# A change to a kernel

A Trainium2 kernel in raw Bass. Each change is traced through the code before it is run; then its result is given, and at the end why.

## The inputs

From the reference program:

~~~python
kernel_name = 'mk_gnn_preln_d4_gnn_r8_96d3c5'
~~~

The reference program's inputs, by name, type and shape:

~~~text
x: float32 [12500, 64]
src: int32 [200000]
dst: int32 [200000]
edge_attr_3: float32 [200000, 3]
L0_gnn_W: float32 [8, 64, 64]
L0_gnn_root: float32 [64, 64]
L0_gnn_gamma: float32 [64]
L0_gnn_beta: float32 [64]
L1_gnn_W_l: float32 [64, 64]
L1_gnn_W_r: float32 [64, 64]
L1_gnn_att: float32 [64]
L1_gnn_bias: float32 [64]
L2_gnn_W0: float32 [64, 64]
L2_gnn_b0: float32 [64]
L2_gnn_W1: float32 [64, 64]
L2_gnn_b1: float32 [64]
L2_gnn_W2: float32 [64, 64]
L2_gnn_b2: float32 [64]
L3_gnn_W: float32 [64, 128]
L3_gnn_b: float32 [64]
~~~

## The kernel

This version passes the check below. Parts that the changes do not touch are left out, as marked.

~~~python
import concourse.bass as bass
from concourse import mybir
from contextlib import ExitStack
def gnn_stack_kernel(
    nc, x, src, dst, edge_attr, W0, root, gamma, beta, W_l, W_r, att, bias1,
    gW0, gb0, gW1, gb1, gW2, gb2, W3, b3, out,
):
    fp32 = mybir.dt.float32
    bf16 = mybir.dt.bfloat16
    fp32r = mybir.dt.float32r
    i32 = mybir.dt.int32
    u8 = mybir.dt.uint8
# ... lines 13 to 15 left out
    P = 128
    N, F = x.shape
    E = src.shape[0]
    D = edge_attr.shape[1]
    KS = W0.shape[0]
    T = (N + P - 1) // P
    TF = N // P
    NR = N - TF * P
    J = 4
    S = 8
    SD = 4
    GE = J * P
    NG = -(-E // (GE * S)) * S
    IT = NG // S
    NB = -(-NG * J // P)
    CH = NB * P
# ... lines 32 to 34 left out
    BG = 28
    BC = BG * J
    NBLK = NG // BG
    TG = 7
    NT = T // TG
    TS = 2 * TG
    NS = T // TS
    assert NBLK * BG == NG and NBLK % 2 == 0 and 2 * BG % S == 0 and BG > 2 * S
    assert TS * NS == T and NT % 2 == 0 and KS == 2 ** D and D == 3 and 2 * F == P
    ID = 35
    DC = ID * S * J
    DB = ID * S // (2 * BG)
    SB = 41
    S0 = 1
    NX = 1
    NY = 13
    TWIN = 2
    MANY = 2048
    QT = 4
    QC = QT * P
    NQ = 13
    QROWS = P * T
    UB = 7
    NU = T // UB
    UC = UB * QC
# ... lines 60 to 65 stand in the diff
    LI = SI + NQ * QI
    NSC = 2 * (NBLK // 2 - S0) + NX + NBLK
    DP = NSC * SB + NY
    FAR = 1 << 24
    JR, JS = 16, 64
    assert DB * 2 * BG == ID * S and DC == DP and LI == IT and NU * UB == T and NU % 2 == 0 and BG <= SB <= 2 * BG
    assert MANY <= TWIN * DC and MANY <= 2048 and MANY + P * DC <= E and (NQ * QROWS + JR) * QC < 2 ** 27 and JR * QC == P * JS and NQ * QROWS % JR == 0 and 2 * UC == 4 * 2 * TG * P and NU == 2 * NP and S * GE >= MANY and P % F == 0
# ... lines 73 to 79 stand in the diff
    dense = nc.dram_tensor("dense", ((NQ * QROWS + JR) * QC, 1), u8).ap()
    dense_rows = dense[0:NQ * QROWS * QC, :].rearrange("(q p x) o -> p q (x o)", q=NQ, p=P)
    bounds_dram = nc.dram_tensor("bounds_dram", (NB * P // J * 2,), i32).ap()
    ctx = ExitStack()
    with ctx:
        def sb(name, shape, dt=fp32):
            return ctx.enter_context(nc.sbuf_tensor(name, shape, dt))
        def pb(name, cols):
            return ctx.enter_context(nc.psum_tensor(name, [P, cols], fp32))
        def sem(name):
            return ctx.enter_context(nc.semaphore(name))
        X = sb("X", [P, T * F])
        A = sb("A", [P, T * F])
        RC = T * F + F
        AC = T * F + T * 3 * F // 2 + RC
        with nc.sbuf_tensor("arena", [P, AC], fp32) as arena:
            H = arena[:, 0:T * F]
            Q = arena[:, T * F:AC - RC].bitcast(bf16)
            R = arena[:, AC - RC:AC]
# ... lines 99 to 108 left out
        Xv, Hv, Av, Rv = (a[:, 0:T * F].rearrange("p (t f) -> p t f", f=F) for a in (X, H, A, R))
        srci = sb("srci", [P, max(CH, (NBLK + 1) * BC)], i32)
        dstf = sb("dstf", [P, CH])
# ... lines 112 to 118 stand in the diff
        ones = sb("ones", [P, P])
        iota_row = sb("iota_row", [P, P])
        tile_base = sb("tile_base", [P, T])
        node_no = sb("node_no", [P, T])
        pad_mask = sb("pad_mask", [P, 1])
        spare_no = sb("spare_no", [P, 1])
# ... lines 125 to 134 stand in the diff
        att_col = sb("att_col", [P, 1])
        bias_cols = sb("bias_cols", [F, 3])
        bias_cur = sb("bias_cur", [F, 1])
# ... lines 138 to 150 left out
        raw_dst = A[:, 0:NB * P].bitcast(i32).rearrange("p (b e) -> p b e", b=NB)
        raw_src = A[:, NB * P:2 * NB * P].bitcast(i32).rearrange("p (b e) -> p b e", b=NB)
        rawf_dst = A[:, 2 * NB * P:3 * NB * P].rearrange("p (b e) -> p b e", b=NB)
# ... lines 154 to 170 stand in the diff
        o = SD * GE
        neg = Q32[:, o:o + GE]
        sT = Q32[:, o + GE:o + 3 * GE]
# ... lines 174 to 187 left out
        in_tile = stage[:, 0:DC].bitcast(i32)
        marks = stage[:, 0:2 * GE].bitcast(bf16).rearrange("p (w k j n) -> p w k j n", w=2, k=2, j=J)
        floor = sb("floor", [P, 1])
# ... lines 191 to 203 stand in the diff
        xr_lo = sb("xr_lo", [P, 2 * F], fp32r)
        SV = 4
        panel = [a[:, h * UC // 4:(h + 1) * UC // 4].bitcast(u8) for a in (stage, hT, arena_panels) for h in range(2)]
        panel += [early[:, :].bitcast(u8)]
        row_part = sb("row_part", [P, F])
        psAB = pb("psAB", 2048)
        psA, psB = psAB[:, 0:1024], psAB[:, 1024:2048]
        psCD = pb("psCD", 1024)
# ... lines 212 to 218 stand in the diff
        loaded_params = sem("loaded_params")
        raw_clear = sem("raw_clear")
        pool_const = sem("pool_const")
# ... lines 222 to 225 left out
        set_e = sem("set_e")
# ... lines 227 to 257 left out
        panel_turned = [sem(f"panel_turned{w}") for w in range(2)]
        panel_used = [sem(f"panel_used{w}") for w in range(2)]
        dense_moved = sem("dense_moved")
        dense_folded = sem("dense_folded")
        dense_added = sem("dense_added")
        marks_ready = sem("marks_ready")
        marks_used = sem("marks_used")
        most_read = sem("most_read")
# ... lines 266 to 270 left out
        table_rows = sem("table_rows")
        table_ready = sem("table_ready")
        staged = sem("staged")
        prod_t = sem("prod_t")
# ... lines 275 to 278 left out
        list_ready = sem("list_ready")
        block_copied = sem("block_copied")
        gathered = [sem(f"gathered{s}") for s in range(S)]
# ... lines 282 to 293 stand in the diff
        xr_ready = sem("xr_ready")
        s_ready = sem("s_ready")
        sT_ready = sem("sT_ready")
# ... lines 297 to 311 left out
        block = ctx.enter_context(nc.Block())
        SPLINE, GAT, GCN, SAGE = 0, 1, 2, 5
# ... lines 314 to 320 left out
        def wait_apart(eng, register, semaphore, target):
            eng.reg_mov(register, target)
            eng.wait_ge(loaded_edges, 16 * 9)
            eng.wait_ge(semaphore, register)
        def group_bounds(eng, i, regs):
            eng.load(regs, bounds[0:1, bass.ds(i * 2 * S, 2 * S)])
        def tiles(eng, regs, s):
            lo = eng.snap(regs[2 * s], min_val=0, max_val=T - 1)
            hi = eng.snap(regs[2 * s + 1], min_val=1, max_val=T)
            return eng.Fori(lo, hi)
# ... lines 331 to 337 left out
        def registers(eng, name, n):
            regs = [eng.alloc_register(f"{name}{k}") for k in range(n)]
            for r in regs:
                eng.reg_mov(r, 0)
            return regs
        def shift(eng, regs, value):
            for k in range(len(regs) - 1, 0, -1):
                eng.reg_mov(regs[k], regs[k - 1])
            eng.reg_mov(regs[0], value)
        def ring(v, back, slots, stride, width=None):
            return bass.ds(((v + (slots - back) % slots) & (slots - 1)) * stride, width or stride)
        def this_visit(eng, visit):
            return eng.snap(visit, min_val=1, max_val=NG * T + LAG)
        LAG = 4
# ... lines 352 to 354 left out
        def _(sp):
# ... lines 356 to 375 left out
            for k in range(TWIN + 1):
                for n, lst in enumerate((dst, src)[:1 if k == TWIN else 2]):
                    rows, at = (P, MANY) if k == TWIN else (P - k, k * DC)
                    sp.dma_start(lists[2 * k + n][0:rows, :],
                                 lst[at:at + rows * DC].rearrange("(p c) -> p c", c=DC)).then_inc(lists_loaded, 16)
            def dst_pass():
                with sp.Fori(0, IT) as i:
                    for s in range(S):
                        sp.wait_ge(bc_free[s % SD], i * (S // SD) + (s // SD + 1))
# ... lines 385 to 392 stand in the diff
                         zeros[:, 0:JS]).then_inc(zeroed, 16)
            for q in range(NQ):
                for u in range(NU // 2):
                    sp.dma_start(dense_rows[:, q, u * 2 * UC:(u + 1) * 2 * UC], zeros).then_inc(zeroed, 16)
            sp.wait_ge(table_rows, 2)
            rows = gat_tab.rearrange("(t p) (a f) -> p t a f", p=P, a=2)
            for a in range(2):
                sp.dma_start(rows[:, :, a, :], Av).then_inc(table_ready, 16)
# ... lines 401 to 408 left out
            turned, need = registers(sp, "sp_turned", 2)
# ... lines 410 to 430 left out
        def _(pool):
# ... lines 432 to 442 left out
            nc.gpsimd.memset(hT[:, 0:(TWIN - 1) * P], 0.0).then_inc(pool_step, 1)
            pool.wait_ge(pool_step, 6)
# ... lines 445 to 451 stand in the diff
            def copy_cells(cell, times, half, block):
                pool.reg_add(pool_cells_copied, pool_cells_copied, 2)
                at = slice(half * SB, (half + 1) * SB)
                nc.gpsimd.tensor_copy(cell_block[:, at], cell[:, bass.ds(block * SB, SB)]).then_inc(cells_copied, 1)
                nc.gpsimd.tensor_copy(count_block[:, at], times[:, bass.ds(block * SB, SB)]).then_inc(cells_copied, 1)
            def scatter(c):
                pool.reg_add(pool_cells, pool_cells, 16)
                pool.wait_ge(loaded_edges, 16 * 9)
                pool.wait_ge(cells_copied, pool_cells_copied)
                pool.wait_ge(scattered, pool_cells)
                nc.gpsimd.indirect_dma_start(
                    out=dense, out_offset=bass.IndirectOffsetOnAxis(ap=cell_block[:, c:c + 1], axis=0),
                    in_=count_block[:, c:c + 1], in_offset=None, compute_op=ALU.add,
                ).then_inc(scattered, 16)
            def edge_loop(table, dest, first, last, cells=None):
                block0 = cells[2] if cells else 0
                with pool.Fori(first, last) as i:
                    for h in range(2):
                        for k in range(BG):
                            s = (h * BG + k) % S
                            if k == S:
                                copy_block(1 - h, i * 2 + (h + 1))
                                if cells:
                                    copy_cells(cells[0], cells[1], (block0 + h + 1) % 2, i * 2 + (block0 + h + 1))
                            pool.reg_add(pool_count, pool_uses, (h * BG + k) // S + 1)
                            if s >= LAG:
                                pool.reg_add(pool_count, pool_count, pool_early)
                            pool.wait_ge(loaded_edges, 16 * 9)
                            pool.wait_ge(block_copied, pool_copied)
                            pool.wait_ge(slot_free[s], pool_count)
                            lo, hi = k * SB // BG, (k + 1) * SB // BG
                            for j in range(J):
                                c = h * BC + k * J + j
                                nc.gpsimd.indirect_dma_start(
                                    out=dest[:, s, j, :], out_offset=None, in_=table,
                                    in_offset=bass.IndirectOffsetOnAxis(ap=idx_block[:, c:c + 1], axis=0),
                                ).then_inc(gathered[s], 16)
# ... lines 489 to 499 stand in the diff
            pool.wait_ge(cells_copied, 2)
            nc.gpsimd.indirect_dma_start(
# ... lines 502 to 508 stand in the diff
                for k in range(SB):
# ... lines 510 to 516 stand in the diff
            for k in range(NY):
                scatter(NSC % 2 * SB + k)
# ... lines 519 to 529 stand in the diff
        def _(act):
            def bc(v, n=F):
# ... lines 532 to 539 stand in the diff
            for k, w in enumerate((gW0, gW1, gW2)):
                act.dma_start(w_gcn[:, k * F:(k + 1) * F], w).then_inc(loaded_params, 16)
            act.dma_start(w3_raw[:, :], W3).then_inc(loaded_params, 16)
            for k, v in enumerate((gb0, gb1)):
                act.dma_start(bias_cols[:, k + 1:k + 2], v.rearrange("(f a) -> f a", a=1)).then_inc(loaded_params, 16)
            for a in range(2):
                act.dma_start(att_col[a * F:(a + 1) * F, :], att.rearrange("(f a) -> f a", a=1)).then_inc(loaded_params, 16)
# ... lines 547 to 558 left out
            def stage_tiles(parts, first, func=ACT.Copy):
                K = sum(p.shape[2] for p in parts)
                with act.Fori(0, NT // 2) as i:
                    for w in range(2):
                        to = stage[:, w * TG * P:w * TG * P + TG * K].rearrange("p (t k) -> p t k", k=K)
                        act.wait_ge(prod_t, i * 2 + (first + w + 1))
                        at = 0
                        for part in parts:
                            k = part.shape[2]
# ... lines 568 to 591 stand in the diff
            node_step(A[:, :], H[:, :], ACT.Square)
            node_step(bn[:, 3 * F:4 * F], bn[:, 3 * F:4 * F], ACT.Sqrt)
# ... lines 594 to 662 left out
        def _(pe):
# ... lines 664 to 668 left out
            for n, (rows, k) in enumerate(jobs):
                if n >= 2:
                    pe.wait_ge(set_e, n - 1)
                nc.tensor.transpose(psA[:, (n % 2) * 512:(n % 2) * 512 + P], rows, ident[:, :]).then_inc(set_t, 1)
            nc.tensor.transpose(psB[0:NB, 0:P], cmm[:, 0:NB], ident[:, :]).then_inc(set_t, 1)
# ... lines 674 to 679 stand in the diff
                b = min(a + 512, DC)
                ins = nc.tensor.matmul(psAB[:, a:b], shift_by[0], work[0][:, a:b], start=True, stop=True)
            ins.then_inc(twins_shifted, 1)
            pe.wait_ge(twins_known, 2)
            nc.tensor.matmul(psC[:, 0:4], ones[:, :], bn[:, 0:4], start=True, stop=True).then_inc(twins_shifted, 1)
            pe_count = pe.alloc_register("pe_count")
            def product(K, weights, NW, first, parts=1, staged_before=None):
                with pe.Fori(0, NT // 2) as i:
                    for w in range(2):
                        wait_apart(pe, pe_count, staged, i * (2 * parts) + (staged_before + (w + 1) * parts))
                        for k in range(TG):
                            at = w * TG * P + k * K
                            ins = nc.tensor.transpose(ps_turned[w][0:K, k * P:(k + 1) * P], stage[:, at:at + K], ident[:, :])
                        ins.then_inc(prod_t, 1)
                    for w in range(2):
                        pe.wait_ge(prod_te, i * 2 + (first + w + 1))
                        for k in range(TG):
                            at = w * TG * P + k * P
                            ins = nc.tensor.matmul(ps_product[w][:, k * NW:(k + 1) * NW], hT[0:K, at:at + P], weights,
                                                   start=True, stop=True)
                        ins.then_inc(prod_m, 1)
            regs = [pe.alloc_register(f"pe_bound{k}") for k in range(2 * S)]
# ... lines 702 to 735 stand in the diff
                nc.tensor.matmul(psC[:, 0:F], ones[:, :], bn[:, n * F:(n + 1) * F], start=True, stop=True).then_inc(bn_sum, 1)
            product(F, w_gat[:, :], 2 * F, G_GAT, staged_before=NT)
            pe.reg_mov(visit, 0)
# ... lines 739 to 742 left out
            def gat_visit(s):
# ... lines 744 to 750 left out
                for j in range(J):
                    ins = nc.tensor.transpose(psC[:, j * P:(j + 1) * P], pr[:, j * P:(j + 1) * P], ident[:, :])
# ... lines 753 to 768 left out
                for j in range(J):
                    o = pe.snap(slots[3], min_val=0, max_val=(S - 1) * J * P)
                    ins = nc.tensor.matmul(psD[:, 0:F], prT[:, j * P:(j + 1) * P], gath[:, bass.ds(o + j * P, F)],
                                           start=(j == 0), stop=(j == J - 1))
                ins.then_inc(att_sum, 1)
            def count_sources(i, s):
                pe.wait_ge(marks_ready, i * S + (s + 1))
                if s == 0:
                    pe.wait_ge(most_read, i + 1)
                for j in range(J):
                    ins = nc.tensor.matmul(psE[:, 0:P], marks[:, s % 2, 0, j, :], marks[:, s % 2, 1, j, :],
                                           start=(s == 0 and j == 0), stop=(s == S - 1 and j == J - 1))
                ins.then_inc(marks_used, 1)
            pe.wait_ge(visits_init, 2)
            for first, last, counted in ((0, ID, True), (ID, IT, False)):
                with pe.Fori(first, last) as i:
                    group_bounds(pe, i, regs)
# ... lines 786 to 792 stand in the diff
                gat_visit(0)
            pe.wait_ge(over_known, 1)
            nc.tensor.matmul(psC[:, 0:4], ones[:, :], over[:, :], start=True, stop=True).then_inc(over_summed, 1)
            pe.reg_mov(visit, 0)
# ... lines 797 to 803 stand in the diff
                    pe.reg_add(visit, visit, 1)
                    v = this_visit(pe, visit)
                    pe.wait_ge(oh16_ready, visit)
                    for j in range(J):
                        ins = nc.tensor.matmul(psAB[:, ring(v, 0, SV, 512, 2 * F)],
                                               oT[:, (s % SV) * GE + j * P:(s % SV) * GE + (j + 1) * P], gath_sum[:, s, j, :],
                                               start=(j == 0), stop=(j == J - 1))
                    ins.then_inc(sum16_ready, 1)
            def dense_unit(u):
# ... lines 813 to 819 left out
                for k in range(UB):
                    ins = nc.tensor.matmul(psC, arena_r[:, (u * UB + k) * 2 * F:(u * UB + k + 1) * 2 * F], counts[w][:, k * QC:(k + 1) * QC],
# ... lines 822 to 871 left out
        def _(dve):
            chain = [0]
            def link(ins):
                chain[0] += 1
                ins.then_inc(link_sem, 1)
                dve.wait_ge(link_sem, chain[0])
# ... lines 878 to 888 left out
            V.tensor_reduce(cmm[:, NB:2 * NB], rawf_dst, AX, ALU.max).then_inc(rows_float, 1)
            for n in range((2 + D) * NB):
                b = n % NB
                ps = psA[:, (n % 2) * 512:(n % 2) * 512 + P]
                at = slice(b * P, (b + 1) * P)
                dve.wait_ge(set_t, n + 1)
                if n < NB:
                    V.tensor_copy(dstf[:, at], ps).then_inc(set_e, 1)
                elif n < 2 * NB:
# ... lines 898 to 908 stand in the diff
            V.tensor_reduce(bf[:, :, 0], psB[0:NB, 0:P].rearrange("b (g j) -> b g j", j=J), AX, ALU.min)
            link(V.tensor_reduce(bf[:, :, 1], psB[0:NB, 512:512 + P].rearrange("b (g j) -> b g j", j=J), AX, ALU.max))
# ... lines 911 to 915 left out
            dve.wait_ge(set_t, (2 + D) * NB + 3)
# ... lines 917 to 922 left out
            V.tensor_scalar(pad_mask[:, :], node_no[:, T - 1:T], float(N), None, ALU.is_lt)
            link(V.memset(cnt[:, :], 0.0))
# ... lines 925 to 931 stand in the diff
                asked[0] += 1
                ins.then_inc(node_vec, 1)
                dve.wait_ge(node_act, asked[0])
            def layernorm_relu(rows=Hv):
# ... lines 936 to 941 left out
                return V.scalar_tensor_tensor(rows, Rv, 0.0, over_features(s2[:, :]), ALU.max, ALU.mult)
            regs = [dve.alloc_register(f"dve_bound{k}") for k in range(2 * S)]
            visit = dve.alloc_register("dve_visit")
# ... lines 945 to 952 stand in the diff
            link(V.engine_nop())
            dve.wait_ge(lists_loaded, 16 * (2 * TWIN + 1))
# ... lines 955 to 976 left out
            link(V.scalar_tensor_tensor(work[0], ints[3], spare_no[:, 0:1], work[4], ALU.subtract, ALU.mult))
            V.tensor_scalar(ints[1], work[2], float(NQ * QROWS), None, ALU.add)
# ... lines 979 to 1038 stand in the diff
                        dve.wait_ge(prod_t, i * 2 + (first + w + 3))
                        V.tensor_copy(hT[0:K, w * TG * P:(w + 1) * TG * P], ps_turned[w][0:K, 0:TG * P]).then_inc(prod_te, 1)
                    for w in range(2):
                        dve.wait_ge(prod_m, i * 2 + (first + w + 1))
# ... lines 1043 to 1079 left out
            def gat_out(tiles, ps):
                ps = ps[:, 0:TG * 2 * F].rearrange("p (t a f) -> p t a f", a=2, f=F)
# ... lines 1082 to 1092 left out
            link(V.tensor_tensor(Hv, Hv, over_tiles(vec(ATT)), ALU.mult))
            V.memset(den[:, :], 1.0)
            link(V.tensor_reduce(mx[:, :], Hv, AX, ALU.add))
# ... lines 1096 to 1102 stand in the diff
            V.memset(pr, 0.0)
            V.memset(decay[:, :], 1.0)
            V.memset(row_sum[:, :], 0.0)
            V.tensor_scalar(oT.rearrange("p (a n) -> p a n", n=P), iota_row[:, :].unsqueeze(1).to_broadcast([P, 4 * J, P]),
                            0.0, None, ALU.mult)
            for semaphore in (s_ready, sT_ready, e_ready, p_ready, neg_ready, att_sum):
                V.engine_nop().then_inc(semaphore, 1)
            V.engine_nop().then_inc(visits_init, 1)
# ... lines 1111 to 1354 left out
~~~

## The check

Each version is built for the chip and then run in the instruction-level simulator with its race detector on. The run must end, and the outputs must be finite and agree with the reference within bounds. A version can fail by a data race, a semaphore race, a deadlock, NaN or inf, wrong values, a read of memory that it has not written, or a refusal by the build. The simulator fills memory that was never written with NaN and refuses most reads of bytes that still belong to an earlier tile.

## Change 1, to the kernel above

~~~diff
--- before.py
+++ after.py
@@ -60,6 +60,10 @@
     NP = 7
     CAP = 120
     LEAD = 8
+    RS = 4
+    TC = KS * F
+    MC = F + 2
+    SR = 8
     AT = 5 * QC
     SI = ID + 1
     QI = 1
@@ -73,7 +77,7 @@
     BIG = 1.0e30
     EPS = 1e-5
     SLOPE = 0.2
-    spline_tab = nc.dram_tensor("spline_tab", (T * P, F), fp32).ap()
+    spline_tab = nc.dram_tensor("spline_tab", (T * P, KS * F), fp32).ap()
     gat_tab = nc.dram_tensor("gat_tab", (T * P, 2 * F), fp32).ap()
     sum_tab = nc.dram_tensor("sum_tab", (T * P, 2 * F), fp32).ap()
     dst_rows = nc.dram_tensor("dst_rows", (CH * P,), fp32).ap()
@@ -112,7 +116,6 @@
         idx_block = sb("idx_block", [P, 2 * BC], i32)
         gath = sb("gath", [P, S * J * P])
         bounds = sb("bounds", [1, NB * P // J * 2], i32)
-        gath_spline = gath[:, :].rearrange("p (s j c) -> p s j c", s=S, j=J)[:, :, :, 0:F]
         gath_gat = gath[:, :].rearrange("p (s j c) -> p s j c", s=S, j=J)
         gath_sum = gath[:, :].bitcast(fp32r).rearrange("p (s j c) -> p s j c", s=S, j=J)
         ident = sb("ident", [P, P])
@@ -125,10 +128,11 @@
         vecs = sb("vecs", [P, 8 * F])
         GAM, BET, ATT, B1, GB, B3 = 0, 1, 2, 3, 4, 7
         early = sb("early", [P, UC // 4])
-        w_spline, bn = early[:, 0:4 * F], early[:, 4 * F:8 * F]
-        w3_raw, w_gat = early[0:F, 8 * F:10 * F], early[0:F, 10 * F:12 * F]
-        w_root = early[0:F, 12 * F:13 * F]
-        assert KS // 2 == 4 and 13 * F <= UC // 4
+        w_terms, bn = early[0:F, 0:8 * F], early[:, 8 * F:12 * F]
+        w3_raw = early[0:F, 12 * F:14 * F]
+        assert KS == 8 and 14 * F <= UC // 4
+        w_root = sb("w_root", [F, F])
+        w_gat = sb("w_gat", [F, 2 * F])
         w_gcn = sb("w_gcn", [F, 3 * F])
         w_cur = sb("w_cur", [F, F])
         w3 = sb("w3", [2 * F, F])
@@ -154,17 +158,23 @@
         raw_att = R[:, 0:NB * P * D].rearrange("p (b e) -> p b e", b=NB)
         rawf_src = H[:, 0:NB * P].rearrange("p (b e) -> p b e", b=NB)
         wmin = H[:, NB * P:2 * NB * P].rearrange("p (b e) -> p b e", b=NB)
-        hat = Q[:, 0:NG * J * D * 4].bitcast(fp32).rearrange("p (c d w) -> p c d w", d=D, w=2)
-        z = R[:, 0:2 * J * KS * F].rearrange("p (w j c) -> p w j c", w=2, j=J)
-        o = 2 * J * KS * F
-        zt = R[:, o:o + GE]
-        o += GE
-        hat2 = R[:, o:o + 4 * J].rearrange("p (j a b) -> p j a b", a=2, b=2)
-        o += 12 * J
+        frac = Q[:, :].bitcast(fp32)[:, 0:NG * J * D]
+        frac3 = frac.rearrange("p (c d) -> p c d", d=D)
+        o = NG * J * D
+        turned_rows = [Q[:, :].bitcast(fp32)[0:F, o + w * TG * P:o + (w + 1) * TG * P] for w in range(2)]
+        edge_rows = [gath[:, k * J * TC:(k + 1) * J * TC] for k in range(2)]
+        edge_rows += [Q[:, :].bitcast(fp32)[:, o:o + J * TC], R[:, 0:J * TC]]
+        edge_rows = [a.rearrange("p (j c) -> p j c", j=J) for a in edge_rows]
+        assert len(edge_rows) == RS and o + J * TC <= T * 3 * F // 2 and 2 * J * TC <= S * J * P and 2 * TG * P <= J * TC
+        made = R[:, 0:SR * TC].rearrange("p (t c) -> p t c", c=TC)
+        mixed = R[:, J * TC + 4 * J * MC:J * TC + 4 * J * MC + J * TC // 2].rearrange("p (j c) -> p j c", j=J)
+        message = R[:, J * TC:J * TC + 4 * J * MC].rearrange("p (w j c) -> p w j c", w=4, j=J)
+        assert J * TC + 4 * J * MC + J * TC // 2 <= 4 * DC and SR * TC <= RC
+        o = 4 * DC
         cell_a, times_a = R[:, o:o + DC].bitcast(i32), R[:, o + DC:o + DC + DC // 4].bitcast(u8)
         lists = [A[:, k * DC:(k + 1) * DC].bitcast(i32) for k in range(2 * TWIN + 1)]
         work = [R[:, k * DC:(k + 1) * DC] for k in range(4)] + [hT[:, (TWIN - 1) * P:(TWIN - 1) * P + DC]]
-        assert 4  * DC <= o and o + DC + DC // 2 <= RC and (2 * TWIN + 1) * DC <= T * F and 2 * (NBLK - 2 * S0) // 2 * SB + SB <= DC
+        assert o + DC + DC // 2 <= RC and (2 * TWIN + 1) * DC <= T * F and 2 * (NBLK - 2 * S0) // 2 * SB + SB <= DC
         shift_by = [hT[:, k * P:(k + 1) * P] for k in range(TWIN - 1)]
         Q32 = Q[:, :].bitcast(fp32)
         dst_bc = Q32[:, 0:SD * GE].rearrange("p (s e) -> p s e", s=SD)
@@ -191,13 +201,9 @@
         neg_max = sb("neg_max", [P, 1])
         diff = sb("diff", [P, 1])
         gmax = sb("gmax", [P, 1])
-        edge_count = sb("edge_count", [P, 4])
         decay = sb("decay", [P, 4])
         row_sum = sb("row_sum", [P, 4])
-        ones_r = sb("ones_r", [P, 2], fp32r)
         one_hot = sb("one_hot", [P, 4 * GE], fp32r)
-        oh32r = one_hot[:, 0:GE].rearrange("p (j n) -> p j n", j=J)
-        oh32 = one_hot[:, 0:GE].bitcast(fp32).rearrange("p (j n) -> p j n", j=J)
         oT = one_hot[:, :]
         oT32 = one_hot[:, :].bitcast(fp32)
         xr_hi = sb("xr_hi", [P, 2 * F], fp32r)
@@ -212,7 +218,7 @@
         psC, psD = psCD[:, 0:512], psCD[:, 512:1024]
         psE = pb("psE", 1024)
         row_sums = psAB[:, :].rearrange("p (w c) -> p w c", w=SV)
-        hat8 = psB[:, 0:KS * J].rearrange("p (j a b) -> p j a b", a=2, b=4)
+        made_banks = [a[:, k * TC:(k + 1) * TC] for a in (psCD, psE) for k in range(2)]
         ps_turned, ps_product = (psA, psB), (psCD, psE)
         loaded_edges = sem("loaded_edges")
         loaded_nodes = sem("loaded_nodes")
@@ -282,12 +288,18 @@
         slot_free = [sem(f"slot_free{s}") for s in range(S)]
         bc_ready = [sem(f"bc_ready{s}") for s in range(SD)]
         bc_free = [sem(f"bc_free{s}") for s in range(SD)]
-        hat2_ready = sem("hat2_ready")
-        hat8_ready = sem("hat8_ready")
-        z_ready = sem("z_ready")
-        oh_ready = [sem(f"oh_ready{j}") for j in range(J)]
-        oh_used = [sem(f"oh_used{j}") for j in range(J)]
-        zt_ready = sem("zt_ready")
+        tab_turned = sem("tab_turned")
+        tab_copied = sem("tab_copied")
+        tab_times_w = sem("tab_times_w")
+        tab_made = [sem(f"tab_made{k}") for k in range(2)]
+        tab_stored = [sem(f"tab_stored{k}") for k in range(SR // 2)]
+        terms_ready = sem("terms_ready")
+        row_landed = [sem(f"row_landed{k}") for k in range(RS)]
+        row_free = [sem(f"row_free{k}") for k in range(RS)]
+        mixed_a = sem("mixed_a")
+        mixed_b = sem("mixed_b")
+        message_ready = sem("message_ready")
+        hot_ready = sem("hot_ready")
         spline_sum = sem("spline_sum")
         spline_added = sem("spline_added")
         mask_ready = sem("mask_ready")
@@ -385,8 +397,12 @@
                         row = dst_rows[bass.ds(i * (S * GE) + s * GE, GE)]
                         sp.dma_start(dst_bc[:, s % SD, :],
                                      row.rearrange("(a e) -> a e", a=1).to_broadcast([P, GE])).then_inc(bc_ready[s % SD], 16)
-            sp.wait_ge(table_rows, 1)
-            sp.dma_start(spline_tab.rearrange("(t p) f -> p t f", p=P), Hv).then_inc(table_ready, 16)
+            tab_rows = spline_tab.rearrange("(t p) c -> p t c", p=P)
+            for n in range(T // 2):
+                for k in range(2):
+                    sp.wait_ge(tab_made[k], n + 1)
+                at = (2 * n) % SR
+                sp.dma_start(tab_rows[:, 2 * n:2 * n + 2, :], made[:, at:at + 2, :]).then_inc(tab_stored[n % (SR // 2)], 16)
             sp.wait_ge(zero_ready, 1)
             zeros = stage[:, :].bitcast(u8)
             sp.dma_start(dense[NQ * QROWS * QC:(NQ * QROWS + JR) * QC, :].rearrange("(p x) o -> p (x o)", p=P),
@@ -445,7 +461,7 @@
             for k in range(1, TWIN):
                 nc.gpsimd.affine_select(out=shift_by[k - 1], in_=shift_by[k - 1], compare_op=ALU.not_equal, fill=1.0,
                                         base=k, pattern=[[-1, P]], channel_multiplier=1).then_inc(pool_const, 1)
-            pool_count, pool_uses, pool_early, pool_copied, pool_cells, pool_cells_copied = registers(pool, "pool_count", 6)
+            pool_count, pool_uses, pool_early, pool_copied, pool_cells, pool_cells_copied, pool_rows = registers(pool, "pool_count", 7)
             def copy_block(half, block):
                 pool.reg_add(pool_copied, pool_copied, 1)
                 nc.gpsimd.tensor_copy(idx_block[:, half * BC:(half + 1) * BC], srci[:, bass.ds(block * BC, BC)]).then_inc(block_copied, 1)
@@ -489,11 +505,35 @@
                                 if cells and (j == J - 1 or j == 1 and hi - lo == 2):
                                     scatter((block0 + h) % 2 * SB + (hi - 1 if j == J - 1 else lo))
                     pool.reg_add(pool_uses, pool_uses, 2 * BG // S)
+            def spline_loop(first, last, cells=None):
+                block0 = cells[2] if cells else 0
+                with pool.Fori(first, last) as i:
+                    for h in range(2):
+                        for k in range(BG):
+                            s = (h * BG + k) % S
+                            if k == S:
+                                copy_block(1 - h, i * 2 + (h + 1))
+                                if cells:
+                                    copy_cells(cells[0], cells[1], (block0 + h + 1) % 2, i * 2 + (block0 + h + 1))
+                            pool.reg_add(pool_count, pool_rows, (h * BG + k) // RS + 1)
+                            pool.wait_ge(loaded_edges, 16 * 9)
+                            pool.wait_ge(block_copied, pool_copied)
+                            pool.wait_ge(row_free[s % RS], pool_count)
+                            lo, hi = k * SB // BG, (k + 1) * SB // BG
+                            for j in range(J):
+                                c = h * BC + k * J + j
+                                nc.gpsimd.indirect_dma_start(
+                                    out=edge_rows[s % RS][:, j, :], out_offset=None, in_=spline_tab,
+                                    in_offset=bass.IndirectOffsetOnAxis(ap=idx_block[:, c:c + 1], axis=0),
+                                ).then_inc(row_landed[s % RS], 16)
+                                if cells and (j == J - 1 or j == 1 and hi - lo == 2):
+                                    scatter((block0 + h) % 2 * SB + (hi - 1 if j == J - 1 else lo))
+                    pool.reg_add(pool_rows, pool_rows, 2 * BG // RS)
             pool.wait_ge(list_ready, 1)
             copy_block(0, 0)
-            pool.wait_ge(table_ready, 16)
-            pool.reg_add(pool_early, pool_early, 1)
-            edge_loop(spline_tab, gath_spline, 0, S0)
+            for k in range(SR // 2):
+                pool.wait_ge(tab_stored[k], 16 * len(range(k, T // 2, SR // 2)))
+            spline_loop(0, S0)
             pool.wait_ge(cells_ready, 1)
             copy_cells(cell_a, times_a, 0, 0)
             pool.wait_ge(zeroed, 16 * (1 + NQ * NU // 2))
@@ -502,7 +542,7 @@
                 out=dense, out_offset=bass.IndirectOffsetOnAxis(ap=cell_block[:, 0:1], axis=0),
                 in_=stage[:, :].bitcast(u8)[:, 0:1], in_offset=None, compute_op=ALU.add,
             ).then_inc(scattered, 16)
-            edge_loop(spline_tab, gath_spline, S0, NBLK // 2, (cell_a, times_a, -2 * S0))
+            spline_loop(S0, NBLK // 2, (cell_a, times_a, -2 * S0))
             pool.wait_ge(cells_moved, 1)
             n = NBLK - 2 * S0
             for x in range(NX):
@@ -510,7 +550,7 @@
                     scatter((n + x) % 2 * SB + k)
                     if k == 0:
                         copy_cells(cell_b, times_b, (n + x + 1) % 2, n + x + 1)
-            pool.wait_ge(table_ready, 48)
+            pool.wait_ge(table_ready, 32)
             copy_block(0, 0)
             pool.reg_add(pool_early, pool_early, 1)
             edge_loop(gat_tab, gath_gat, 0, NBLK // 2, (cell_b, times_b, n + NX))
@@ -519,11 +559,11 @@
             _, first_block = dense_range(pool, "pool")
             with pool.Fori(0, 3) as layer:
                 copy_block(0, first_block * 2)
-                wait_apart(pool, pool_count, table_ready, layer * (16 * NS) + (48 + 16 * NS))
+                wait_apart(pool, pool_count, table_ready, layer * (16 * NS) + (32 + 16 * NS))
                 pool.reg_add(pool_early, pool_early, 1)
                 edge_loop(sum_tab, gath_sum, first_block, NBLK // 2)
             copy_block(0, first_block * 2)
-            pool.wait_ge(table_ready, 48 + 4 * 16 * NS)
+            pool.wait_ge(table_ready, 32 + 4 * 16 * NS)
             pool.reg_add(pool_early, pool_early, 1)
             edge_loop(sum_tab, gath_sum, first_block, NBLK // 2)
         @block.scalar
@@ -532,8 +572,7 @@
                 return v.rearrange("(a f) -> a f", a=1).to_broadcast([P, n])
             for k, v in ((GAM, gamma), (BET, beta), (ATT, att), (B1, bias1), (GB, gb0), (GB + 1, gb1), (GB + 2, gb2), (B3, b3)):
                 act.dma_start(vec(k), bc(v)).then_inc(loaded_params, 16)
-            act.dma_start(w_spline[:, :].rearrange("p (k o) -> p k o", o=F),
-                          W0.rearrange("(k s) c o -> (s c) k o", s=2)).then_inc(loaded_params, 16)
+            act.dma_start(w_terms.rearrange("p (k o) -> p k o", o=F), W0.rearrange("k c o -> c k o")).then_inc(loaded_params, 16)
             act.dma_start(w_root[:, :], root).then_inc(loaded_params, 16)
             act.dma_start(w_gat[:, 0:F], W_l).then_inc(loaded_params, 16)
             act.dma_start(w_gat[:, F:2 * F], W_r).then_inc(loaded_params, 16)
@@ -568,24 +607,24 @@
                             nc.scalar.activation(to[:, :, at:at + k], part[:, bass.ds(i * (2 * TG) + w * TG, TG), :],
                                                  func).then_inc(staged, 1)
                             at += k
+            def make_rows(t):
+                act.wait_ge(tab_times_w, t + 1)
+                if t >= SR:
+                    act.wait_ge(tab_stored[(t // 2) % (SR // 2)], 16 * (t // SR))
+                nc.scalar.activation(made[:, t % SR, :], made_banks[t % 4], ACT.Copy).then_inc(tab_made[1], 1)
             regs = [act.alloc_register(f"act_bound{k}") for k in range(2 * S)]
             visit = act.alloc_register("act_visit")
             act.reg_mov(visit, 0)
             layernorm_steps()
+            for c in range(NT):
+                act.wait_ge(tab_turned, c + 1)
+                if c >= 2:
+                    act.wait_ge(tab_times_w, (c - 1) * TG)
+                nc.scalar.activation(turned_rows[c % 2], ps_turned[c % 2][0:F, 0:TG * P], ACT.Copy).then_inc(tab_copied, 1)
+                for t in range(max(c - 1, 0) * TG, c * TG if c < NT - 1 else T):
+                    if t % 2 == 1:
+                        make_rows(t)
             act.wait_ge(bounds_loaded, 16)
-            def spline_visit():
-                act.reg_add(visit, visit, 1)
-                v = this_visit(act, visit)
-                act.wait_ge(spline_sum, visit)
-                nc.scalar.activation(edge_count[:, ring(v, 1, 4, 1)], psE[:, ring(v, 1, 2, GE, 1)], ACT.Copy)
-                nc.scalar.activation(zt, psA[:, ring(v, 1, 2, GE)], ACT.Copy).then_inc(zt_ready, 1)
-            with act.Fori(0, IT) as i:
-                group_bounds(act, i, regs)
-                for s in range(S):
-                    with tiles(act, regs, s):
-                        spline_visit()
-            with act.Fori(0, 2):
-                spline_visit()
             node_step(s2[:, :], s2[:, :], ACT.Sqrt)
             act.wait_ge(scattered, 16)
             stage_tiles([Hv], G_ROOT)
@@ -674,6 +713,23 @@
             nc.tensor.transpose(psB[0:NB, 512:512 + P], cmm[:, NB:2 * NB], ident[:, :]).then_inc(set_t, 1)
             pe.wait_ge(loaded_params, 16 * 20)
             nc.tensor.transpose(psC[:, 0:F], w3_raw[:, :], ident[0:F, 0:F]).then_inc(set_t, 1)
+            def turn_rows(c):
+                for k in range(TG):
+                    ins = nc.tensor.transpose(ps_turned[c % 2][0:F, k * P:(k + 1) * P], Hv[:, c * TG + k, :], ident[:, :])
+                ins.then_inc(tab_turned, 1)
+            pe.wait_ge(table_rows, 1)
+            for c in range(2):
+                turn_rows(c)
+            pe.wait_ge(terms_ready, 1)
+            for c in range(NT):
+                pe.wait_ge(tab_copied, c + 1)
+                for t in range(c * TG, (c + 1) * TG):
+                    if t >= 4:
+                        pe.wait_ge(tab_made[t % 2], t // 2 - 1)
+                    nc.tensor.matmul(made_banks[t % 4], turned_rows[c % 2][:, (t - c * TG) * P:(t - c * TG + 1) * P], w_terms,
+                                     start=True, stop=True).then_inc(tab_times_w, 1)
+                if c + 2 < NT:
+                    turn_rows(c + 2)
             pe.wait_ge(pool_const, TWIN)
             pe.wait_ge(twins_known, 1)
             for a in range(0, DC, 512):
@@ -702,34 +758,20 @@
             visit = pe.alloc_register("pe_visit")
             pe.reg_mov(visit, 0)
             pe.wait_ge(bounds_loaded, 16)
-            def spline_visit(w):
-                pe.reg_add(visit, visit, 1)
-                v = this_visit(pe, visit)
-                count = ring(v, 0, 2, GE, 2)
-                for k in range(KS // 2):
-                    block = psA[:, bass.ds((v & 1) * GE + k * P, P)]
-                    for j in range(J):
-                        if k == 0:
-                            pe.wait_ge(oh_ready[j], visit)
-                        nc.tensor.matmul(block, z[:, w, j, k * P:(k + 1) * P], oh32[:, j, :],
-                                         start=(j == 0), stop=(j == J - 1))
-                        if k == KS // 2 - 1:
-                            nc.tensor.matmul(psE[:, count], oh32r[:, j, :], ones_r[:, :], start=(j == 0),
-                                             stop=(j == J - 1)).then_inc(oh_used[j], 1)
-                pe.wait_ge(zt_ready, visit)
-                for k in range(KS // 2):
-                    ins = nc.tensor.matmul(psCD[:, ring(v, 1, 2, GE, F)], zt[:, k * P:(k + 1) * P], w_spline[:, k * F:(k + 1) * F],
-                                           start=(k == 0), stop=(k == KS // 2 - 1))
-                ins.then_inc(spline_sum, 1)
             pe.wait_ge(visits_init, 1)
             with pe.Fori(0, IT) as i:
                 group_bounds(pe, i, regs)
                 for s in range(S):
-                    pe.wait_ge(z_ready, i * S + (s + 1))
+                    pe.wait_ge(message_ready, i * S + (s + 2))
                     with tiles(pe, regs, s):
-                        spline_visit(s % 2)
-            with pe.Fori(0, 2):
-                spline_visit(0)
+                        pe.reg_add(visit, visit, 1)
+                        v = this_visit(pe, visit)
+                        pe.wait_ge(hot_ready, visit)
+                        for j in range(J):
+                            ins = nc.tensor.matmul(psAB[:, ring(v, 0, SV, 512, MC)],
+                                                   oT32[:, (s % SV) * GE + j * P:(s % SV) * GE + (j + 1) * P],
+                                                   message[:, s % SV, j, :], start=(j == 0), stop=(j == J - 1))
+                        ins.then_inc(spline_sum, 1)
             product(F, w_root[:, :], F, G_ROOT, staged_before=0)
             for n in range(2):
                 pe.wait_ge(bn_ask, n + 1)
@@ -786,7 +828,7 @@
                     for s in range(S):
                         if counted:
                             count_sources(i, s)
-                        pe.wait_ge(gathered[s], (i + (GAT * IT + 1)) * (16 * J))
+                        pe.wait_ge(gathered[s], (i + 1) * (16 * J))
                         with tiles(pe, regs, s):
                             gat_visit(s)
             with pe.Fori(0, LAG):
@@ -797,7 +839,7 @@
             first, _ = dense_range(pe, "pe")
             landed, turned, moved, added, pieces = registers(pe, "pe_sum", 5)
             pe.reg_mov(turned, LEAD)
-            pe.reg_mov(landed, 2 * IT * 16 * J)
+            pe.reg_mov(landed, IT * 16 * J)
             def sum_group(s):
                 pe.wait_ge(gathered[s], landed)
                 with tiles(pe, regs, s):
@@ -898,11 +940,10 @@
                     V.tensor_copy(srci[:, at], ps).then_inc(set_e, 1)
                 else:
                     w = min(P, NG * J - b * P)
-                    V.tensor_scalar(hat[:, b * P:b * P + w, n // NB - 2, 1], ps[:, 0:w], 0.0, 1.0, ALU.max, ALU.min).then_inc(set_e, 1)
+                    V.tensor_scalar(frac3[:, b * P:b * P + w, n // NB - 2], ps[:, 0:w], 0.0, 1.0, ALU.max, ALU.min).then_inc(set_e, 1)
             dve.wait_ge(set_e, (2 + D) * NB)
             V.tensor_copy(srci[:, NBLK * BC:(NBLK + 1) * BC], srci[:, 0:BC]).then_inc(list_ready, 1)
             V.memset(stage[:, :], 0.0).then_inc(zero_ready, 1)
-            link(V.tensor_scalar(hat[:, :, :, 0], hat[:, :, :, 1], -1.0, 1.0, ALU.mult, ALU.add))
             dve.wait_ge(set_t, (2 + D) * NB + 2)
             bf = bnd_f[:, :].rearrange("b (g w) -> b g w", w=2)
             bi = bnd_i[:, :].rearrange("b (g w) -> b g w", w=2)
@@ -925,7 +966,7 @@
             V.tensor_tensor(fold[:, :], ident[:, 0:F], ident[:, F:2 * F], ALU.add)
             dve.wait_ge(rows_stored, 16)
             V.memset(A[P - 32:P, 2 * DC:(2 * TWIN + 1) * DC].bitcast(i32), FAR).then_inc(lists_clear, 1)
-            for semaphore in slot_free + bc_free + [prod_t, prod_t] + panel_used + LEAD * panel_turned + [dense_added, dense_folded, marks_used, marks_used, most_read]:
+            for semaphore in slot_free + row_free[0:RS - 1] + bc_free + [prod_t, prod_t] + panel_used + LEAD * panel_turned + [dense_added, dense_folded, marks_used, marks_used, most_read]:
                 V.engine_nop().then_inc(semaphore, 1)
             asked = [0]
             def ask_act(ins):
@@ -945,8 +986,20 @@
             dve.reg_mov(visit, 0)
             def free_slot(s):
                 V.engine_nop().then_inc(slot_free[s], 1)
+            dve.wait_ge(loaded_params, 16 * 20)
+            for d in range(D):
+                w = w_terms.rearrange("p (a b c) -> p a b c", b=2, c=F << d)
+                link(V.tensor_tensor(w[:, :, 1, :], w[:, :, 1, :], w[:, :, 0, :], ALU.subtract))
+            V.engine_nop().then_inc(terms_ready, 1)
             dve.wait_ge(loaded_nodes, 32)
             layernorm_relu().then_inc(table_rows, 1)
+            for t in range(0, T, 2):
+                dve.wait_ge(tab_times_w, t + 1)
+                if t >= SR:
+                    dve.wait_ge(tab_stored[(t // 2) % (SR // 2)], 16 * (t // SR))
+                V.tensor_copy(made[:, t % SR, :], made_banks[t % 4]).then_inc(tab_made[0], 1)
+            for k in range(SR // 2):
+                dve.wait_ge(tab_stored[k], 16 * len(range(k, T // 2, SR // 2)))
             d, s = lists[0::2], lists[1::2]
             bad, flag = bn[:, 0:4], dense_ok[:, 0:1]
             ints = [a.bitcast(i32) for a in work]
@@ -979,60 +1032,74 @@
             link(V.tensor_scalar(ints[3], work[0], spare_no[:, 0:1], None, ALU.add))
             link(V.tensor_scalar(ints[1], ints[1], 9, None, ALU.logical_shift_left))
             V.tensor_tensor(cell_a[:, 0:DC], ints[1], ints[3], ALU.bitwise_or).then_inc(cells_ready, 1)
+            V.engine_nop().then_inc(row_free[RS - 1], 1)
             link(V.engine_nop())
             link(V.memset(A[:, :], 0.0))
             dve.wait_ge(bounds_loaded, 16)
-            V.memset(edge_count[:, :], 0.0)
-            V.tensor_copy(ones_r[:, :], ones[:, 0:2])
-            for a in (psA, psCD, psE):
-                V.memset(a[:, :], 0.0)
-            for semaphore in oh_used + [spline_sum, spline_added]:
+            V.memset(message, 1.0)
+            V.memset(row_sums[:, :, 0:MC], 0.0)
+            for semaphore in [spline_sum] * (SV - 1) + [spline_added, message_ready]:
                 V.engine_nop().then_inc(semaphore, 1)
             V.engine_nop().then_inc(visits_init, 1)
             then = registers(dve, "dve_tile", 5)
-            def spline_visit(t, chunk_col):
-                dve.reg_add(visit, visit, 1)
-                shift(dve, then, t)
-                for j in range(J):
-                    dve.wait_ge(oh_used[j], visit)
-                    if chunk_col is None:
-                        V.tensor_scalar(oh32r[:, j, :], iota_row[:, :], 0.0, None, ALU.mult).then_inc(oh_ready[j], 1)
-                    else:
-                        V.tensor_scalar(oh32r[:, j, :], iota_row[:, :], tile_base[:, bass.ds(t, 1)],
-                                        dstf[:, bass.ds(chunk_col + j, 1)], ALU.add, ALU.is_equal).then_inc(oh_ready[j], 1)
-                dve.wait_ge(spline_sum, visit)
-                dve.wait_ge(spline_added, visit)
-                u = dve.snap(then[2], min_val=0, max_val=T - 1)
-                v = this_visit(dve, visit)
+            adds = dve.alloc_register("dve_spline_adds")
+            dve.reg_mov(adds, 1)
+            late = dve.alloc_register("dve_spline_late")
+            dve.reg_mov(late, 0)
+            need = dve.alloc_register("dve_spline_need")
+            ends = registers(dve, "dve_spline_ends", SV)
+            for e in ends:
+                dve.reg_mov(e, SV - 1)
+            def add_spline(count, back):
+                u = dve.snap(then[back], min_val=0, max_val=T - 1)
+                v = this_visit(dve, count)
+                dve.wait_ge(spline_sum, count)
+                dve.wait_ge(spline_added, adds)
+                bank = ring(v, SV - 1, SV, 512, F)
+                ones_at = ring(v, SV - 1, SV, 512, 1)
                 o_t, c_t = Av[:, bass.ds(u, 1), :], cnt[:, bass.ds(u, 1)]
-                V.tensor_tensor(o_t, o_t, psCD[:, ring(v, 2, 2, GE, F)].unsqueeze(1), ALU.add)
-                V.tensor_tensor(c_t, c_t, edge_count[:, ring(v, 2, 4, 1)], ALU.add).then_inc(spline_added, 1)
+                V.tensor_tensor(o_t, o_t, psAB[:, bank].unsqueeze(1), ALU.add)
+                V.tensor_tensor(c_t, c_t, psAB[:, F:4 * 512][:, ones_at], ALU.add).then_inc(spline_added, 1)
+                dve.reg_add(adds, adds, 1)
             def give_back(s):
                 free_slot((s - LAG) % S)
+            def mix(out, rows, col, d, n):
+                for j in range(J):
+                    f = frac[:, bass.ds(col * D + (j * D + d), 1)]
+                    ins = V.scalar_tensor_tensor(out[:, j, 0:n], rows[:, j, n:2 * n], f, rows[:, j, 0:n], ALU.mult, ALU.add)
+                return ins
             with dve.Fori(0, IT) as i:
                 group_bounds(dve, i, regs)
                 for s in range(S):
                     col = i * (S * J) + s * J
-                    h3 = hat[:, bass.ds(col, J), :, :]
-                    V.tensor_tensor(hat2, h3[:, :, 1, :].unsqueeze(3).to_broadcast([P, J, 2, 2]),
-                                    h3[:, :, 0, :].unsqueeze(2).to_broadcast([P, J, 2, 2]), ALU.mult).then_inc(hat2_ready, 1)
-                    dve.wait_ge(hat2_ready, i * S + (s + 1))
-                    V.tensor_tensor(hat8, h3[:, :, 2, :].unsqueeze(3).to_broadcast([P, J, 2, 4]),
-                                    hat2.rearrange("p j a b -> p j (a b)").unsqueeze(2).to_broadcast([P, J, 2, 4]),
-                                    ALU.mult).then_inc(hat8_ready, 1)
-                    dve.wait_ge(hat8_ready, i * S + (s + 1))
-                    dve.wait_ge(gathered[s], (i + 1) * (16 * J))
-                    V.tensor_tensor(z[:, s % 2, :, :].rearrange("p j (k f) -> p j k f", f=F),
-                                    gath_spline[:, s, :, :].unsqueeze(2).to_broadcast([P, J, KS, F]),
-                                    hat8.rearrange("p j a b -> p j (a b)").unsqueeze(3).to_broadcast([P, J, KS, F]),
-                                    ALU.mult).then_inc(z_ready, 1)
+                    rows = edge_rows[s % RS]
+                    dve.reg_mov(need, ends[SV - 1])
+                    dve.wait_ge(row_landed[s % RS], i * (S // RS * 16 * J) + (s // RS + 1) * 16 * J)
+                    dve.wait_ge(message_ready, i * S + (s + 1))
+                    mix(mixed, rows, col, 2, 4 * F).then_inc(mixed_a, 1)
+                    dve.wait_ge(mixed_a, i * S + (s + 1))
+                    mix(mixed, mixed, col, 1, 2 * F).then_inc(mixed_b, 1)
+                    V.engine_nop().then_inc(row_free[s % RS], 1)
+                    dve.wait_ge(loaded_edges, 16 * 9)
+                    dve.wait_ge(spline_sum, need)
+                    dve.wait_ge(mixed_b, i * S + (s + 1))
+                    mix(message[:, s % SV, :, :], mixed, col, 0, F).then_inc(message_ready, 1)
                     with tiles(dve, regs, s) as t:
-                        spline_visit(t, col)
-                    give_back(s)
-            with dve.Fori(0, 2) as t:
-                spline_visit(t, None)
-            for s in range(LAG):
-                give_back(s)
+                        dve.reg_add(visit, visit, 1)
+                        shift(dve, then, t)
+                        dve.wait_ge(loaded_edges, 16 * 9)
+                        dve.wait_ge(spline_sum, need)
+                        V.scalar_tensor_tensor(oT[:, (s % SV) * GE:(s % SV + 1) * GE].rearrange("p (j n) -> p j n", j=J),
+                                               iota_row[:, :].unsqueeze(1).to_broadcast([P, J, P]),
+                                               tile_base[:, bass.ds(t, 1)],
+                                               dstf[:, bass.ds(col, J)].unsqueeze(2).to_broadcast([P, J, P]),
+                                               ALU.add, ALU.is_equal).then_inc(hot_ready, 1)
+                        dve.reg_add(need, visit, SV - 1)
+                        add_spline(visit, SV - 1)
+                    shift(dve, ends, need)
+            for k in range(SV - 1):
+                dve.reg_add(late, visit, k + 1)
+                add_spline(late, SV - 2 - k)
             def product_steps(first, K, evac):
                 with dve.Fori(0, NT // 2) as i:
                     for w in range(2):
@@ -1096,7 +1163,7 @@
             ask_act(V.engine_nop())
             link(V.tensor_tensor(R[:, 0:T * F], R[:, 0:T * F], H[:, :], ALU.subtract))
             link(V.tensor_tensor(Xv, Xv, over_tiles(vec(B1)), ALU.add))
-            dve.wait_ge(table_ready, 48)
+            dve.wait_ge(table_ready, 32)
             V.memset(neg, -BIG)
             for a in (psA, psB, psCD):
                 V.memset(a[:, :], 0.0)
~~~

### Trace

1. Hunks in order.
   - Constants RS=4, TC=KS·F, MC=F+2, SR=8. `spline_tab` rows widen to KS·F.
   - `gath_spline` goes. `early` is re-cut as `w_terms` and `bn`; `w_root` and `w_gat` become own tensors.
   - `hat`, `z`, `zt` give way to `frac`, `turned_rows`, `edge_rows`, `made`, `mixed`, `message` in Q, R and gath.
   - `edge_count` and `ones_r` go; `made_banks` lie on psCD and psE; semaphores are replaced.
   - SP stores the table in 2-tile pairs. Pool gets `spline_loop`, and `table_ready` targets drop by 16.
   - ACT copies turned rows and odd table tiles; its spline visits go.
   - PE builds the table and does one product per visit in psAB; `gathered` targets drop by one IT round.
   - DVE forms term weights, evacuates even tiles, mixes rows and adds with a lag of 3.

2. Sizes. NU = 2·NP = 14 and UB = 7 give T = 98, NT = 14, F = 64. DC = 35·8·4 = 1120. DC == DP gives NSC = 27, so NBLK = 14, NG = 392, IT = 49. TC = 512, MC = 66, RC = 6336, and Q holds 9408 words. `frac` is Q 0..4704, `turned_rows` 4704..6496, `edge_rows[2]` 4704..6752. In R, `edge_rows[3]` is 0..2048, `message` 2048..3104, `mixed` 3104..4128, `cell_a` from 4480. `made` is R 0..4096. `early` is 896 words = 14F exactly. Every assert holds.

3. Algebra. Does differencing reproduce the basis? `c=F << d` makes `b` bit d of k, so `w1 - w0` yields multilinear coefficients. `mix` takes d=2 over the upper 4F, then d=1 over 2F, then d=0 over F. The old `hat2` had d=0 as its fastest bit, so the bit order agrees. `frac3[..., d]` sits at c·3+d, and the reader uses `col * D + (j * D + d)`. Closed.

4. Weights. `w_terms` is loaded in the DMA that replaced `w_spline`; there are still 20 parameter DMAs (8+1+1+2+3+1+2+2). DVE waits 16·20, links each difference, then raises `terms_ready`, on which PE waits.

5. Table on PE and ACT. `turn_rows(c+2)` rewrites ps_turned[c%2] after `tab_copied` c+1. ACT rewrites `turned_rows[c%2]` after `tab_times_w` ≥ (c-1)·7, when chunks through c-2 are multiplied. Bank t%4 at t=4 needs `tab_made[0]` ≥ 1, and at t=97 `tab_made[1]` ≥ 47, the evacuation of t=93. Evens go to DVE and odds to ACT, with one 512-word bank each, so DVE and ACT share no bank.
   Is there a cycle? At c=2 ACT waits for turn 2, which PE issues after chunk 0. Chunk 0 needs odd tiles up to 1 made for t=5, and ACT makes chunk 0's tiles in its c=1 turn, before that wait. At c=13 it makes 84..97. Closed.

6. Stores. Pair n uses slots 2n%8 and semaphore n%4. A writer at t=8 waits 16·1 on semaphore 0, and at t=96 waits 16·12: pair 44 is stored. The next store on that semaphore follows this wait, so no two stores share it in flight. Pool waits for 13, 12, 12 and 12 stores, the whole 49. PE has finished every matmul by then, so gathers into Q 4704.. are safe.

7. R reuse. `made` follows layernorm's use of R, through `table_rows` and `tab_times_w`. DVE waits for all stores before touching `work`. Pool may fill R 0..2048 only after `row_free[3]`, raised by an ENGINE_NOP behind the `cell_a` operation. The Trainium skill says the VectorE queue is strict FIFO and an ENGINE_NOP reaches the engine; on the pipeline drain, it says the next operation starts when the pipe is empty. It also warns that this drain is not a visibility fence for same-engine reads after writes, but here earlier reads are being closed. Closed. `message` memset comes after the linked work.

8. Pool cycle. `spline_loop(0, 1)` blocks at its fourth group until `cells_ready`. DVE needs the lists and PE's twins for that; PE's twin work follows the table, and neither needs pool gathers. Closed. Use n of a row slot waits n+1, met by the initial one plus n releases; `pool_rows` adds 56/4 = 14 per trip. At k=8 the waits imply that groups through 3 of this half were consumed, so the other index half is idle.

9. DVE mixing. For i=0, s=0 `row_landed[0]` must reach 64; s=4 asks 128; i=48, s=7 asks 48·128+128 = 6272, the 98th use. `message_ready` g+1 protects `mixed` from group g-1's last read. `mixed_a` and `mixed_b` order the three mixes. The row is freed after `mixed_a`, when its only reader is done. The scalars, rows and outputs start on partition 0, so the quadrant hazard does not arise.

10. Slot reuse of `message` and one-hot. `ends[3]` is group g-4's target. With visits it becomes V+3, and `spline_sum` starts at 3, so it means visit V finished. Does an empty group break this? Here the bounds give every group at least one visit, so it pushes its own V+3, which is right. A second tile of one group waits on the previous visit before rewriting the one-hot. PE waits `message_ready` g+2, counting the initial one. Closed.

11. Sums. Visit v writes bank v&3 and DVE reads (v+1)&3, the result of v-3. Visits 1, 2, 3 read zeroed banks 2, 3, 0; visit 4 reads bank 1, written at visit 1. PE reaches bank v only after `hot_ready` v, queued behind the add at v-1. `then[3]` matches; the tail uses 2, 1, 0 with V+1..V+3. Column F of each bank carries the ones, giving the count. `spline_added` covers repeated read-modify-writes.

12. Can the root product overwrite psA before the tail adds? PE waits for `staged`, and ACT stages after `node_step(s2...)`. DVE's ask is left out. But DVE blocks in `ask_act`, while the old ACT ran its spline visits before serving that step. An ask before DVE's spline loop would therefore have hung the passing version, so it comes after the loop, and the new tail ends that loop's section. Closed.

13. Later counts. `gathered` now starts at 0 for GAT: (i+1)·64, and sums start at IT·64. `slot_free`, `pool_uses` and `pool_early` all lose the spline round together. `table_ready` is 32 at GAT. GAT clears psA, psB and psCD, and psE's counting begins with start=True.

14. Resources. SBUF grows 256+512 bytes less 24; the total cannot be formed. Semaphores rise by ten and DVE registers by seven; the full allocations are left out.

15. No ordering or value fault was found. The riskiest access is the rewriting of message and one-hot slots under data-dependent visits, closed by `dve.wait_ge(spline_sum, need)`. What remains is unseen resource limits and unseen counts. The forecast is a pass.

Verdict before the run: it passes the check (chance of passing: 82 in 100).

### Result

The version passed the check. It also gave the right result on a Trainium2 chip.

## Why change 1 passed

A near version failed with a data race:

~~~text
RaceCondition: Single-core race (core 0)
WRITE(arena) without proper synchronization with prior op READ(arena) which is DVE instruction #241, but this WRITE is only synchronized with DVE instructions through #239.
Prior Instruction I-13222 : DVE TensorScalarPtr out=[dt.float32@arena_set+17728:[[22016, 128], [1, 64]]] in=[dt.float32@arena_set+18848:[[22016, 128], [1, 64]], dt.float32@arena_set:R[DVE_tmp_13227][[22016, 128], [1, 1]], dt.float32@arena_set+18784:[[22016, 128], [1, 64]]] op0=AluOpType.mult reverse0=False op1=AluOpType.add reverse1=False apply_transpose=False is_tensor_scalar_addr=False is_scalar_tensor_tensor=True is_tensor_tensor_scan=False negate_second_output=False 
[cut]
~~~

From that version to this one:

~~~diff
--- before.py
+++ after.py
@@ -763,5 +763,5 @@
                 group_bounds(pe, i, regs)
                 for s in range(S):
-                    pe.wait_ge(message_ready, i * S + (s + 1))
+                    pe.wait_ge(message_ready, i * S + (s + 2))
                     with tiles(pe, regs, s):
                         pe.reg_add(visit, visit, 1)
@@ -1039,5 +1039,5 @@
             V.memset(message, 1.0)
             V.memset(row_sums[:, :, 0:MC], 0.0)
-            for semaphore in [spline_sum] * (SV - 1) + [spline_added]:
+            for semaphore in [spline_sum] * (SV - 1) + [spline_added, message_ready]:
                 V.engine_nop().then_inc(semaphore, 1)
             V.engine_nop().then_inc(visits_init, 1)
@@ -1076,4 +1076,5 @@
                     dve.reg_mov(need, ends[SV - 1])
                     dve.wait_ge(row_landed[s % RS], i * (S // RS * 16 * J) + (s // RS + 1) * 16 * J)
+                    dve.wait_ge(message_ready, i * S + (s + 1))
                     mix(mixed, rows, col, 2, 4 * F).then_inc(mixed_a, 1)
                     dve.wait_ge(mixed_a, i * S + (s + 1))
~~~

The easiest place to break is `mixed`, a single buffer rewritten by every group. The last mix of group g-1, `mix(message[:, s % SV, :, :], mixed, col, 0, F)`, reads it. The first mix of group g, `mix(mixed, rows, col, 2, 4 * F)`, overwrites it.

`dve.wait_ge(message_ready, i * S + (s + 1))` keeps them apart. With one starting increment, g+1 means that group g-1's last mix has completed. PE needs group g itself, hence `(s + 2)`.

The near version lacked the wait. Its message names the prior read. R begins at word 6272 + 9408 = 15680 of the arena, so output 17728 is `message` slot 0, j = 0 (R + 2048). Inputs 18784 and 18848 are `mixed` (R + 3104) at columns 0 and 64. That is the d = 0 mix. The write is cut off in the message, which says only that it is synchronized with DVE through #239 while the read is #241. The next instruction in the loop that writes those words is the next group's d = 2 mix, and the repair puts its wait directly before it.

The rule follows from the message and the repair together: a later DVE write over words that an earlier DVE instruction read needs a wait that covers the read, or an explicit drain, between them. The Trainium skill states the missing fence for a same-engine read after write, not for this order. Whether the near version harms a chip is not run.

The trace in hindsight. Step 9 decided it: it names the `message_ready` wait at g+1 as the guard of `mixed` against group g-1's last read, and that read is the one in the near version's message. Step 10 has PE's g+2 right. 

Step 12 infers the place of a left-out ask, and step 14 leaves the SBUF total, the semaphores and the registers open; the pass settles both for the build and the simulator. Step 7 leans on queue order and the drain for an ENGINE_NOP releasing `row_free[3]`; the skill says an operation that is not held can start earlier, so that closure is weaker than worded. Step 15 ranks the message and one-hot slots as riskiest, while the near version broke at `mixed`.

To carry over. When a Vector loop reuses one scratch buffer across trips, look for a semaphore wait from the last read of one trip to the first write of the next. If a starting increment is added for it, recount every other waiter on that semaphore.
